# A change to a kernel

A Trainium2 kernel in Tile. Each change is traced through the code before it is run; then its result is given, and at the end why.

## The inputs

From the reference program:

~~~python
kernel_name = 'mk_conv_seq_d2_conv_nhwc64_633ae2'
~~~

The reference program's inputs, by name, type and shape:

~~~text
x: float32 [8, 128, 128, 64]
L0_conv_w_q: float32 [64, 8]
L0_conv_b_q: float32 [8]
L0_conv_w_k: float32 [64, 8]
L0_conv_b_k: float32 [8]
L0_conv_w_v: float32 [64, 64]
L0_conv_b_v: float32 [64]
L0_conv_gamma: float32 [1]
L1_conv_g1: float32 [64]
L1_conv_b1: float32 [64]
L1_conv_g2: float32 [64]
L1_conv_b2: float32 [64]
L1_conv_w_te: float32 [64, 128]
L1_conv_b_te: float32 [128]
L1_conv_w_fc: float32 [256, 256]
L1_conv_b_fc: float32 [256]
L1_conv_w_tp: float32 [128, 64]
L1_conv_b_tp: float32 [64]
L1_conv_w_fe: float32 [64, 128]
L1_conv_b_fe: float32 [128]
L1_conv_w_dw: float32 [3, 3, 1, 128]
L1_conv_b_dw: float32 [128]
L1_conv_w_fp: float32 [128, 64]
L1_conv_b_fp: float32 [64]
~~~

## The kernel

This version passes the check below.

~~~python
from contextlib import ExitStack
import numpy as np
import concourse.bass as bass
import concourse.tile as tile
from concourse import mybir
from concourse._compat import with_exitstack
from concourse.masks import make_identity
F32 = mybir.dt.float32
BF16 = mybir.dt.bfloat16
I32 = mybir.dt.int32
AF = mybir.ActivationFunctionType
ALU = mybir.AluOpType
AX = mybir.AxisListType
PSUM = bass.MemoryType.PSUM
DRAM = bass.MemoryType.DRAM
P = 128
C = 64
D8 = 8
HID = 128
R = 32
NBLK = P // R
NEG = -1.0e30
EPS = 1e-3
GROUPS = [[0, 64]] + [list(range(k, min(k + 4, 64))) for k in range(1, 64, 4)]
CH = 8
LN = 16
def dft_tables():
    n = np.arange(P)
    kw = np.arange(64)
    ang = 2.0 * np.pi * (np.outer(n, kw) % P) / P
    rw = np.stack([np.cos(ang), -np.sin(ang)], axis=2)
    rw[:, 0, 1] = np.where(n % 2 == 0, 1.0, -1.0)
    rw = rw.reshape(P, P)
    full = 2.0 * np.pi * (np.outer(n, n) % P) / P
    cos, sin = np.cos(full), np.sin(full)
    k = np.arange(64)
    back = 2.0 * np.pi * (np.outer(k, n) % P) / P
    re = 2.0 * np.cos(back) / P
    re[0] = 1.0 / P
    im = -2.0 * np.sin(back) / P
    im[0] = np.where(n % 2 == 0, 1.0, -1.0) / P
    idw = np.concatenate([re, im], axis=0)
    out = np.concatenate([rw, cos, sin, -sin, cos / P, sin / P, -sin / P, idw], axis=1)
    return np.ascontiguousarray(out.astype(np.float32))
TBL_W = 8 * P
def attention(tc, nc, x, w_q, b_q, w_k, b_k, w_v, b_v, gamma, x2):
    NB = x.shape[0]
    with ExitStack() as ctx:
        const = ctx.enter_context(tc.tile_pool(name="a_const", bufs=1))
        xpool = ctx.enter_context(tc.tile_pool(name="a_x", bufs=8))
        p2 = ctx.enter_context(tc.tile_pool(name="a_p2", bufs=2))
        p4 = ctx.enter_context(tc.tile_pool(name="a_p4", bufs=4))
        ps = ctx.enter_context(tc.tile_pool(name="a_ps", bufs=4, space=PSUM))
        ident = const.tile([P, P], F32, tag="ident", name="ident")
        make_identity(nc, ident)
        identb = const.tile([P, P], BF16, tag="identb", name="identb")
        nc.vector.tensor_copy(identb, ident)
        negb = const.tile([P, P], BF16, tag="negb", name="negb")
        nc.vector.tensor_scalar_mul(negb, ident, NEG)
        wq = const.tile([P, 32], F32, tag="wq", name="wq")
        wk = const.tile([P, 32], F32, tag="wk", name="wk")
        bq = const.tile([P, 1], F32, tag="bq", name="bq")
        bk = const.tile([P, 8], F32, tag="bk", name="bk")
        wv = const.tile([P, C], F32, tag="wv", name="wv")
        bv = const.tile([P, C], F32, tag="bv", name="bv")
        gam = const.tile([P, 1], F32, tag="gam", name="gam")
        nc.gpsimd.memset(wq, 0.0)
        nc.gpsimd.memset(wk, 0.0)
        nc.gpsimd.memset(bq, 0.0)
        bk1 = const.tile([P, 1], F32, tag="bk1", name="bk1")
        nc.gpsimd.memset(bk1, 0.0)
        nc.sync.dma_start(out=gam, in_=gamma.unsqueeze(0).to_broadcast([P, 1]))
        for s in range(2):
            nc.sync.dma_start(out=wq[64 * s : 64 * s + 64, 0:D8], in_=w_q)
            nc.sync.dma_start(out=wk[64 * s : 64 * s + 64, 0:D8], in_=w_k)
            nc.sync.dma_start(out=wv[64 * s : 64 * s + 64, :], in_=w_v)
        nc.sync.dma_start(out=bv, in_=b_v.unsqueeze(0).to_broadcast([P, C]))
        for q in range(4):
            nc.sync.dma_start(out=bq[32 * q : 32 * q + D8, :], in_=b_q.unsqueeze(1))
            nc.sync.dma_start(out=bk1[32 * q : 32 * q + D8, :], in_=b_k.unsqueeze(1))
        nc.vector.tensor_copy(bk, bk1.to_broadcast([P, 8]))
        for q in range(4):
            nc.sync.dma_start(out=bk[32 * q + D8 : 32 * q + 2 * D8, :], in_=ident[0:D8, 0:D8])
        nc.vector.tensor_scalar_mul(wv, wv, gam)
        nc.vector.tensor_scalar_mul(bv, bv, gam)
        yh = const.tile([P, P, C + 1], F32, tag="yh", name="yh")
        vbuf = []
        for n in range(3):
            v = const.tile([P, R, C + 1], F32, tag="v%d" % n, name="v")
            nc.gpsimd.memset(v[:, :, C : C + 1], 1.0)
            vbuf.append(v)
        mbuf = []
        for n in range(3):
            m = const.tile([P, 4, 32], F32, tag="m%d" % n, name="m")
            nc.gpsimd.memset(m, 0.0)
            mbuf.append(m)
        class Block:
            def __init__(self, n, xb):
                self.xb = xb
                self.pad = mbuf[n % 3]
                self.mneg = self.pad[:, :, D8 : 2 * D8]
                self.v = vbuf[n % 3]
                self.qt = p2.tile([P, 8, P], F32, tag="qt", name="qt")
                self.kt = p2.tile([P, 8, P], F32, tag="kt", name="kt")
                self.att = {}
            def turn(self):
                self.xts = []
                for t in range(2):
                    tp = ps.tile([P, 8, P], F32, tag="ps", name="tp")
                    for j in range(8):
                        r = 2 * (8 * t + j)
                        nc.tensor.transpose(
                            tp[:, j, :], self.xb[:, r : r + 2, :].rearrange("p s c -> p (s c)"), ident
                        )
                    xt = p4.tile([P, 8, P], F32, tag="xt", name="xt", bufs=3)
                    nc.scalar.copy(xt, tp)
                    self.xts.append(xt)
            def queries(self):
                for w_, t_ in ((wq, self.qt), (wk, self.kt)):
                    pq = ps.tile([P, 2, 4, P], F32, tag="ps", name="pq")
                    for q in range(4):
                        for s in range(2):
                            rows = slice(64 * s, 64 * s + 64)
                            nc.tensor.matmul(
                                pq[32 * q : 32 * q + 32, s, :, :], lhsT=w_[rows, :],
                                rhs=self.xts[q // 2][rows, 4 * (q % 2) : 4 * (q % 2) + 4, :],
                                start=True, stop=True,
                            )
                    dst = t_.rearrange("p (j s) w -> p s j w", s=2)
                    if w_ is wq:
                        nc.scalar.activation(dst, pq, AF.Identity, bias=bq)
                    else:
                        b_ = bk.rearrange("p (j s) -> p s j", s=2).unsqueeze(3).to_broadcast([P, 2, 4, P])
                        nc.vector.tensor_tensor(dst, pq, b_, ALU.add)
            def values(self, t):
                vps = ps.tile([P, 2, 8, C], F32, tag="ps", name="vps")
                for j in range(8):
                    for z in (slice(0, 64), slice(64, 128)):
                        for s in range(2):
                            rows = slice(64 * s, 64 * s + 64)
                            nc.tensor.matmul(
                                vps[z, s, j, :], lhsT=self.xts[t][rows, j, z], rhs=wv[rows, :], start=True, stop=True
                            )
                nc.vector.tensor_tensor(
                    self.v[:, 16 * t : 16 * t + 16, 0:C].rearrange("p (j s) c -> p s j c", s=2), vps,
                    bv.unsqueeze(1).unsqueeze(1).to_broadcast([P, 2, 8, C]), ALU.add,
                )
            def shift(self, mt):
                nc.tensor.transpose(mt, self.pad.rearrange("p q i -> p (q i)"), ident)
                nc.vector.tensor_tensor(self.qt, self.qt, mt.unsqueeze(1).to_broadcast([P, 8, P]), ALU.add)
            def attend(self, a, k, y, extra=None):
                yp = ps.tile([P, 2, 512], F32, tag="ps", name="yp")
                yq = yp[:, :, 0 : 4 * (C + 1)].rearrange("p q (j c) -> p q j c", c=C + 1)
                att = self.att.pop((a, k))
                for q in range(2):
                    for j in range(4):
                        r = 16 * k + 8 * q + 4 * a + j
                        for z in (slice(0, 64), slice(64, 128)):
                            nc.tensor.matmul(
                                yq[z, q, j, :], lhsT=att[:, q, j, z], rhs=self.v[:, r, :], start=True, stop=True
                            )
                if extra is not None:
                    extra(yp)
                dst = y.rearrange("p (k q a j) c -> p k q a j c", k=2, q=2, a=2)[:, k, :, a, :, :]
                nc.scalar.copy(dst, yq)
        def energies(a, k, new, old, masked):
            jobs = []
            if new is not None:
                e1 = ps.tile([P, 2, 4, P], F32, tag="ps", name="e1")
                jobs += [(e1, q, 2 * k + q, new.qt, new.kt, False) for q in range(2)]
            if old is not None:
                e2 = ps.tile([P, 2, 4, P], F32, tag="ps", name="e2")
                jobs += [(e2, q, 2 * (1 - k) + q, old.kt, old.qt, masked) for q in range(2)]
                if masked:
                    for q in range(2):
                        nc.tensor.matmul(
                            e2[:, q, :, :], lhsT=negb, rhs=identb.unsqueeze(1).to_broadcast([P, 4, P]),
                            start=True, stop=False,
                        )
            for j in range(4):
                for e, q, quad, left, right, msk in jobs:
                    rows = slice(32 * quad, 32 * quad + 32)
                    nc.tensor.matmul(
                        e[:, q, j, :], lhsT=left[rows, 4 * a + j, :], rhs=right[rows, 4 * a + j, :],
                        start=not msk, stop=j == 3 or not msk,
                    )
            if new is not None:
                nc.vector.tensor_reduce(
                    new.mneg[:, 2 * k : 2 * k + 2, 4 * a : 4 * a + 4],
                    e1, AX.X, ALU.max, negate=True,
                )
            if old is not None:
                att = p4.tile([P, 2, 4, P], F32, tag="att", name="att", bufs=5)
                nc.scalar.activation(att, e2, AF.Exp)
                old.att[a, 1 - k] = att
        tasks = [(b, way, blk) for b in range(NB) for way in "HW" for blk in range(NBLK)]
        loaded = {}
        state = {}
        img = {}
        later = []
        class Image:
            pass
        def fetch(n):
            if n >= len(tasks):
                return
            b, way, blk = tasks[n]
            xb = loaded[n] = xpool.tile([P, R, C], F32, tag="xb", name="xb")
            lo = blk * R
            if way == "H":
                nc.sync.dma_start(out=xb, in_=x[b, :, lo : lo + R, :])
            else:
                nc.sync.dma_start(out=xb, in_=x[b, lo : lo + R, :, :].rearrange("h w c -> w h c"))
        def begin(n):
            b, way, blk = tasks[n]
            if way == "H":
                if blk == 0:
                    o = img[b] = Image()
                    o.mh = p2.tile([P, P], F32, tag="mh", name="mh")
                    o.mdt = p2.tile([P, 2, P], F32, tag="mdt", name="mdt")
            state[n] = Block(n, loaded.pop(n))
        def target(n):
            b, way, blk = tasks[n]
            o = img[b]
            if way == "H":
                state[n].y = yh[:, blk * R : blk * R + R, :]
            else:
                state[n].y = p2.tile([P, R, C + 1], F32, tag="yw", name="yw", bufs=3)
        def factors(n):
            b, way, blk = tasks[n]
            s, o = state[n], img[b]
            if way == "H":
                nc.vector.tensor_copy(o.mh[:, blk * R : blk * R + R].rearrange("p (q i) -> p q i", q=4), s.mneg)
                return
            mh, mw = o.mdt[:, 0, blk * R : blk * R + R].rearrange("p (q i) -> p q i", q=4), s.mneg
            t = s.t = p2.tile([P, 5, R], F32, tag="tsm", name="tsm")
            nc.gpsimd.tensor_tensor(t[:, 0, :].rearrange("p (q i) -> p q i", q=4), mh, mw, ALU.subtract)
            nc.scalar.activation(t[:, 1, :], t[:, 0, :], AF.Relu)
            nc.scalar.activation(t[:, 2, :], t[:, 0, :], AF.Relu, scale=-1.0)
            nc.scalar.activation(t[:, 1:3, :], t[:, 1:3, :], AF.Exp, scale=-1.0)
        def merge(n):
            b, way, blk = tasks[n]
            s = state.pop(n)
            o = img[b]
            if way == "H":
                if blk == NBLK - 1:
                    tp = ps.tile([P, 2, 512], F32, tag="ps", name="tpm")
                    nc.tensor.transpose(tp[:, 0, 0:P], o.mh, ident)
                    nc.tensor.transpose(tp[:, 1, 0:P], yh[:, :, C], ident)
                    nc.scalar.copy(o.mdt, tp[:, :, 0:P])
                    later.extend((lambda c0=c0: across(o, c0)) for c0 in range(0, C, 8))
                return
            later.append(lambda: divide(s, o, blk))
            later.extend((lambda i=i: combine(s, o, blk, i)) for i in range(0, R, 8))
            later.append(lambda: nc.gpsimd.dma_start(out=x2[b][:, blk * R : blk * R + R, :], in_=s.xb))
        def across(o, c0):
            tp = ps.tile([P, 8, P], F32, tag="ps", name="tpy")
            for c in range(8):
                nc.tensor.transpose(tp[:, c, :], yh[:, :, c0 + c], ident)
            nc.scalar.copy(yh[:, :, c0 : c0 + 8], tp.rearrange("p c h -> p h c"))
        def divide(s, o, blk):
            y, t = s.y, s.t
            dh, dw = o.mdt[:, 1, blk * R : blk * R + R], y[:, :, C]
            nc.gpsimd.tensor_tensor(t[:, 3, :], dh, t[:, 1, :], ALU.mult)
            nc.gpsimd.tensor_tensor(t[:, 4, :], dw, t[:, 2, :], ALU.mult)
            nc.gpsimd.tensor_tensor(t[:, 0, :], t[:, 3, :], t[:, 4, :], ALU.add)
            nc.vector.reciprocal(t[:, 0, :], t[:, 0, :])
            nc.gpsimd.tensor_tensor(
                t[:, 1:3, :], t[:, 1:3, :], t[:, 0, :].unsqueeze(1).to_broadcast([P, 2, R]), ALU.mult
            )
        def combine(s, o, blk, i):
            xv = s.xb[:, i : i + 8, :]
            for k, part in ((1, yh[:, blk * R + i : blk * R + i + 8, 0:C]), (2, s.y[:, i : i + 8, 0:C])):
                nc.gpsimd.tensor_tensor(
                    part, part, s.t[:, k, i : i + 8].unsqueeze(2).to_broadcast([P, 8, C]), ALU.mult
                )
                nc.gpsimd.tensor_tensor(xv, xv, part, ALU.add)
        def flush(n):
            for _ in range(n):
                if later:
                    later.pop(0)()
        for n in range(3):
            fetch(n)
        N = len(tasks)
        E = mybir.EngineType
        with tc.manual_schedule(engines={E.PE, E.Activation, E.DVE, E.Pool}):
            for n in range(-1, N + 1):
                fetch(n + 4)
                new = old = last = None
                masked = False
                if n + 1 < N:
                    begin(n + 1)
                    new = state[n + 1]
                    new.turn()
                if 0 <= n < N:
                    old = state[n]
                    masked = tasks[n][1] == "H"
                    moved = lambda yp: old.shift(yp[:, 0, 384:512])
                if n >= 1:
                    last = state[n - 1]
                    last.attend(1, 1, last.y, moved if old is not None else None)
                elif old is not None:
                    moved(ps.tile([P, 2, 512], F32, tag="ps", name="mt"))
                if new is not None:
                    new.queries()
                flush(1)
                if last is not None:
                    last.attend(1, 0, last.y)
                    merge(n - 1)
                if old is not None:
                    factors(n)
                if new is not None:
                    new.values(0)
                flush(2)
                if new is not None or old is not None:
                    for k in range(2):
                        energies(0, k, new, old, masked)
                flush(1)
                if new is not None:
                    new.values(1)
                flush(2)
                if old is not None:
                    target(n)
                    old.attend(0, 1, old.y)
                    old.attend(0, 0, old.y)
                flush(1)
                if new is not None or old is not None:
                    for k in range(2):
                        energies(1, k, new, old, masked)
                flush(2)
            flush(len(later))
def mixer(tc, nc, x2, tbl, prm, out):
    NB = out.shape[0]
    (g1, b1, g2, b2, w_te, b_te, w_fc, b_fc, w_tp, b_tp, w_fe, b_fe, w_dw, b_dw, w_fp, b_fp) = prm
    HW = float(P * P)
    with ExitStack() as ctx:
        const = ctx.enter_context(tc.tile_pool(name="m_const", bufs=1))
        ps_f = ctx.enter_context(tc.tile_pool(name="m_psf", bufs=2, space=PSUM))
        ps_m = ctx.enter_context(tc.tile_pool(name="m_psm", bufs=4, space=PSUM))
        ident = const.tile([P, P], F32, tag="ident", name="m_ident")
        make_identity(nc, ident)
        tb = const.tile([P, TBL_W], F32, tag="tb", name="tb")
        nc.sync.dma_start(out=tb, in_=tbl)
        rw, cos, sin, nsin, cosn, sinn, nsinn, idw = (tb[:, P * i : P * i + P] for i in range(8))
        wplus = const.tile([P, 2 * HID], F32, tag="wplus", name="wplus")
        wminus = const.tile([P, 2 * HID], F32, tag="wminus", name="wminus")
        dc = const.tile([1, 2 * HID], F32, tag="dc", name="dc")
        bfc = const.tile([P, 2], F32, tag="bfc", name="bfc")
        wtp = const.tile([P, C], F32, tag="wtp", name="wtp")
        wtpn = const.tile([P, C], F32, tag="wtpn", name="wtpn")
        btp = const.tile([1, C], F32, tag="btp", name="btp")
        e0 = const.tile([1, P], F32, tag="e0", name="e0")
        wfe = const.tile([P, 2, HID], F32, tag="wfe", name="wfe")
        bfe = const.tile([P, 1], F32, tag="bfe", name="bfe")
        wdw = const.tile([P, 9], F32, tag="wdw", name="wdw")
        bdw = const.tile([P, 1], F32, tag="bdw", name="bdw")
        wfp = const.tile([P, C], F32, tag="wfp", name="wfp")
        bfp = const.tile([P, C], F32, tag="bfp", name="bfp")
        with tc.tile_pool(name="m_prep", bufs=1) as prep:
            wte = prep.tile([C, HID], F32, tag="wte", name="wte")
            wfc = prep.tile([P, 2, 2 * HID], F32, tag="wfc", name="wfc")
            col = prep.tile([C, 4], F32, tag="col", name="col")
            bte = prep.tile([P, 1], F32, tag="bte", name="bte")
            bfe0 = prep.tile([P, 1], F32, tag="bfe0", name="bfe0")
            wfr = prep.tile([C, HID], F32, tag="wfr", name="wfr")
            nc.sync.dma_start(out=wte, in_=w_te)
            nc.sync.dma_start(out=wfc, in_=w_fc.rearrange("(s p) d -> p s d", p=P))
            for n, v in enumerate((g1, b1, g2, b2)):
                nc.sync.dma_start(out=col[:, n : n + 1], in_=v.unsqueeze(1))
            nc.sync.dma_start(out=bte, in_=b_te.unsqueeze(1))
            nc.sync.dma_start(out=bfe0, in_=b_fe.unsqueeze(1))
            nc.sync.dma_start(out=wfr, in_=w_fe)
            nc.sync.dma_start(out=bfc, in_=b_fc.rearrange("(s p) -> p s", p=P))
            nc.sync.dma_start(out=wtp, in_=w_tp)
            nc.sync.dma_start(out=btp, in_=b_tp.unsqueeze(0))
            nc.sync.dma_start(out=wdw, in_=w_dw.rearrange("a b o d -> d (a b o)"))
            nc.sync.dma_start(out=bdw, in_=b_dw.unsqueeze(1))
            nc.sync.dma_start(out=wfp, in_=w_fp)
            nc.sync.dma_start(out=bfp, in_=b_fp.unsqueeze(0).to_broadcast([P, C]))
            nc.gpsimd.memset(wfe, 0.0)
            cen = prep.tile([C, C], F32, tag="cen", name="cen")
            nc.vector.tensor_scalar(cen, ident[0:C, 0:C], -1.0 / C, None, ALU.add)
            nc.gpsimd.memset(e0, 0.0)
            nc.gpsimd.memset(e0[:, 0:1], HW)
            nc.vector.tensor_scalar_mul(wtpn, wtp, -0.5)
            nc.vector.tensor_scalar_mul(wtp, wtp, 0.5)
            pv = ps_m.tile([P, 2], F32, tag="mm", name="pv")
            nc.tensor.matmul(pv[:, 0:1], lhsT=wte, rhs=col[:, 1:2], start=True, stop=True)
            nc.tensor.matmul(pv[:, 1:2], lhsT=wfr, rhs=col[:, 3:4], start=True, stop=True)
            u = prep.tile([P, 1], F32, tag="u", name="u")
            nc.vector.tensor_scalar(u, pv[:, 0:1], bte, HW, ALU.add, ALU.mult)
            nc.vector.tensor_scalar(bfe, pv[:, 1:2], bfe0, None, ALU.add)
            nc.vector.tensor_scalar_mul(wfr, wfr, col[:, 2:3])
            pf = ps_m.tile([P, HID], F32, tag="mm", name="pf")
            for s in range(2):
                nc.tensor.matmul(pf[64 * s : 64 * s + 64, :], lhsT=cen, rhs=wfr, start=True, stop=True)
                nc.vector.tensor_copy(wfe[64 * s : 64 * s + 64, s, :], pf[64 * s : 64 * s + 64, :])
            pd = ps_m.tile([1, 2 * HID], F32, tag="mm", name="pd")
            nc.tensor.matmul(pd, lhsT=u, rhs=wfc[:, 0, :], start=True, stop=True)
            nc.vector.tensor_copy(dc, pd)
            nc.vector.tensor_scalar_mul(wte, wte, col[:, 0:1])
            pt = ps_m.tile([P, C], F32, tag="mm", name="pt")
            nc.tensor.matmul(pt, lhsT=wte, rhs=cen, start=True, stop=True)
            wtt = prep.tile([P, C], F32, tag="wtt", name="wtt")
            nc.vector.tensor_copy(wtt, pt)
            pw = ps_m.tile([P, 2 * HID], F32, tag="mm", name="pw")
            for s in range(2):
                nc.tensor.matmul(
                    pw[64 * s : 64 * s + 64, :], lhsT=wtt, rhs=wfc[:, s, :], start=True, stop=True
                )
            nc.vector.tensor_copy(wplus, pw)
            nc.vector.tensor_copy(wminus[0:64, :], pw[0:64, :])
            nc.vector.tensor_scalar_mul(wminus[64:128, :], pw[64:128, :], -1.0)
        xp = ctx.enter_context(tc.tile_pool(name="m_x", bufs=2))
        big = ctx.enter_context(tc.tile_pool(name="m_big", bufs=2))
        p2 = ctx.enter_context(tc.tile_pool(name="m_p2", bufs=2))
        def statistics(st, x, h):
            rows = x[:, h : h + LN, :]
            sq = p2.tile([P, LN, C], F32, tag="sq", name="sq")
            nc.scalar.activation(sq, rows, AF.Square)
            nc.vector.tensor_reduce(st[:, 0, h : h + LN], rows, AX.X, ALU.add)
            nc.vector.tensor_reduce(st[:, 1, h : h + LN], sq, AX.X, ALU.add)
        def root(st, lo, hi):
            s, q, t = (st[:, n, lo:hi] for n in range(3))
            nc.vector.tensor_tensor(t, s, s, ALU.mult)
            nc.vector.tensor_scalar(q, q, 1.0 / C, EPS, ALU.mult, ALU.add)
            nc.vector.scalar_tensor_tensor(out=q, in0=t, scalar=-1.0 / (C * C), in1=q, op0=ALU.mult, op1=ALU.add)
            nc.vector.tensor_single_scalar(t.bitcast(I32), q.bitcast(I32), 1, op=ALU.logical_shift_right)
            nc.vector.tensor_scalar(s.bitcast(I32), t.bitcast(I32), -1, 0x5F3759DF, ALU.mult, ALU.add)
            nc.vector.tensor_scalar_mul(q, q, -0.5)
            for _ in range(3):
                nc.vector.tensor_tensor(t, s, s, ALU.mult)
                nc.vector.tensor_tensor(t, t, q, ALU.mult)
                nc.vector.scalar_tensor_tensor(out=s, in0=t, scalar=1.5, in1=s, op0=ALU.add, op1=ALU.mult)
            return s
        images = {}
        def load(b):
            x = xp.tile([P, P, C], F32, tag="x1", name="x1")
            for h in range(0, P, 32):
                nc.sync.dma_start(out=x[:, h : h + 32, :], in_=x2[b][:, h : h + 32, :])
            images[b] = {"x": x}
        def measure(b):
            load(b)
            im = images[b]
            im["st"] = p2.tile([P, 3, P], F32, tag="st1", name="st1")
            yield
            for h in range(0, P, LN):
                statistics(im["st"], im["x"], h)
                yield
            root(im["st"], 0, P)
            yield
        def scale(b):
            im = images[b]
            xn = im["xn"] = big.tile([P, C, P], F32, tag="big", name="xn")
            for h in range(0, P, LN):
                nc.gpsimd.tensor_tensor(
                    xn[:, :, h : h + LN].rearrange("p c h -> p h c"), im["x"][:, h : h + LN, :],
                    im["st"][:, 0, h : h + LN].unsqueeze(2).to_broadcast([P, LN, C]), ALU.mult,
                )
                yield
        def along_w(b):
            im = images[b]
            im["at"] = big.tile([P, P, C], F32, tag="big", name="at")
            for c0 in range(0, C, 4):
                aps = ps_m.tile([P, 4, P], F32, tag="mm", name="aps")
                for c in range(4):
                    nc.tensor.matmul(aps[:, c, :], lhsT=im["xn"][:, c0 + c, :], rhs=rw, start=True, stop=True)
                dst = im["at"][:, :, c0 : c0 + 4].rearrange("p k c -> p c k")
                if (c0 // 4) % 2:
                    nc.scalar.copy(dst, aps)
                else:
                    nc.vector.tensor_copy(dst, aps)
                if c0 % 8 == 4:
                    yield
        def along_h(im, g):
            at = im["at"].rearrange("p (k t) c -> p k t c", t=2)
            fps = ps_m.tile([P, 4, P], F32, tag="mm", name="fps")
            for n, k in enumerate(g):
                if k % 64 == 0:
                    a = at[:, 0, k // 64, :]
                    nc.tensor.matmul(fps[0:64, n, :], lhsT=a, rhs=cos, start=True, stop=True)
                    nc.tensor.matmul(fps[64:128, n, :], lhsT=a, rhs=nsin, start=True, stop=True)
                    continue
                re, im_ = at[:, k, 0, :], at[:, k, 1, :]
                nc.tensor.matmul(fps[0:64, n, :], lhsT=re, rhs=cos, start=True, stop=False)
                nc.tensor.matmul(fps[64:128, n, :], lhsT=im_, rhs=cos, start=True, stop=False)
                nc.tensor.matmul(fps[0:64, n, :], lhsT=im_, rhs=sin, start=False, stop=True)
                nc.tensor.matmul(fps[64:128, n, :], lhsT=re, rhs=nsin, start=False, stop=True)
            f = p2.tile([P, 4, P], F32, tag="f", name="f")
            nc.scalar.copy(f[:, 0 : len(g), :], fps[:, 0 : len(g), :])
            return f
        def channels(g, f):
            n = len(g) * P
            fv = f.rearrange("p k h -> p (k h)")[:, 0:n]
            gs = []
            for half in range(2):
                ps = ps_f.tile([P, 2, 512], F32, tag="fc", name="fcps")
                cols = slice(half * HID, half * HID + HID)
                for sgn, w in enumerate((wplus, wminus)):
                    mean = g[0] == 0
                    nc.tensor.matmul(ps[:, sgn, 0:n], lhsT=w[:, cols], rhs=fv, start=True, stop=not mean)
                    if mean:
                        nc.tensor.matmul(
                            ps[:, sgn, 0:1], lhsT=dc[:, cols], rhs=ident[0:1, 0:1], start=False, stop=True
                        )
                gl = p2.tile([P, 2, 512], F32, tag="gl%d" % half, name="gl")
                nc.scalar.activation(gl[:, :, 0:n], ps[:, :, 0:n], AF.Gelu, bias=bfc[:, half : half + 1])
                nc.gpsimd.tensor_tensor(
                    gl[:, 0, 0:n], gl[:, 0, 0:n], gl[:, 1, 0:n], ALU.add if half == 0 else ALU.subtract
                )
                gs.append(gl)
            return gs
        def project(im, g, gr, gi):
            gps = ps_m.tile([P, 4, 2, C], F32, tag="mm", name="gps")
            halves = [(slice(64 * z, 64 * z + 64), 64 * z) for z in range(2)]
            if g[0] == 0:
                parts = (
                    (0, gr, 0, wtp, True, False), (0, gi, P, wtpn, False, False), (0, None, 0, btp, False, True),
                    (1, gi, 0, wtp, True, False), (1, gr, P, wtp, False, True),
                )
                for t, src, o, w, first, last in parts:
                    for z, zo in halves:
                        a = e0[:, z] if src is None else src[:, 0, o + zo : o + zo + 64]
                        nc.tensor.matmul(gps[z, 0, t, :], lhsT=a, rhs=w, start=first, stop=last)
                k0, n = 0, 1
            else:
                k0, n = g[0], len(g)
                for j in range(n):
                    for t, src in enumerate((gr, gi)):
                        for z, zo in halves:
                            o = j * P + zo
                            nc.tensor.matmul(
                                gps[z, j, t, :], lhsT=src[:, 0, o : o + 64], rhs=wtp, start=True, stop=True
                            )
            if "gt" not in im:
                im["gt"] = big.tile([P, C, 2, 64], F32, tag="big", name="gt")
            nc.scalar.copy(im["gt"][:, :, :, k0 : k0 + n].rearrange("p c t k -> p k t c"), gps[:, 0:n, :, :])
        def middle(b):
            im = images[b]
            pend_fc, pend_tp = None, None
            for g in GROUPS + [None, None]:
                nxt = (g, along_h(im, g)) if g is not None else None
                if pend_tp is not None:
                    gg, (gr, gi) = pend_tp
                    project(im, gg, gr, gi)
                pend_tp = (pend_fc[0], channels(*pend_fc)) if pend_fc is not None else None
                pend_fc = nxt
                yield
        def back(b):
            im = images[b]
            ahead = None
            for c0 in list(range(0, C, 4)) + [None]:
                nxt = (c0, inverse_h(im["gt"], c0)) if c0 is not None else None
                if ahead is not None:
                    inverse_w(im["x"], *ahead)
                ahead = nxt
                yield
        def inverse_h(gt, c0):
            yps = ps_m.tile([P, 4, P], F32, tag="mm", name="yps")
            for c in range(4):
                gr, gi = gt[:, c0 + c, 0, :], gt[:, c0 + c, 1, :]
                nc.tensor.matmul(yps[0:64, c, :], lhsT=gr, rhs=cosn, start=True, stop=False)
                nc.tensor.matmul(yps[64:128, c, :], lhsT=gi, rhs=cosn, start=True, stop=False)
                nc.tensor.matmul(yps[0:64, c, :], lhsT=gi, rhs=nsinn, start=False, stop=True)
                nc.tensor.matmul(yps[64:128, c, :], lhsT=gr, rhs=sinn, start=False, stop=True)
            ys = p2.tile([P, 4, P], F32, tag="ys", name="ys")
            nc.scalar.copy(ys, yps)
            return ys
        def inverse_w(x, c0, ys):
            dps = ps_m.tile([P, 4, P], F32, tag="mm", name="dps")
            nc.tensor.matmul(
                dps.rearrange("p c h -> p (c h)"), lhsT=idw, rhs=ys.rearrange("p c h -> p (c h)"),
                start=True, stop=True,
            )
            xv = x[:, :, c0 : c0 + 4].rearrange("p h c -> p c h")
            nc.vector.tensor_tensor(xv, dps, xv, ALU.add)
        def mlp(b):
            x = images.pop(b)["x"]
            st = p2.tile([P, 3, P], F32, tag="st2", name="st2", bufs=1)
            def expand(k, prev):
                xc = p2.tile([P, CH, C], F32, tag="xc", name="xc")
                rows = slice(k * CH, k * CH + CH)
                nc.gpsimd.tensor_tensor(
                    xc, x[:, rows, :], st[:, 0, rows].unsqueeze(2).to_broadcast([P, CH, C]), ALU.mult
                )
                tp = ps_m.tile([P, 4, P], F32, tag="mm", name="tpn")
                for j in range(4):
                    nc.tensor.transpose(
                        tp[:, j, :], xc[:, 2 * j : 2 * j + 2, :].rearrange("p s c -> p (s c)"), ident
                    )
                xt = p2.tile([P, 4, P], F32, tag="xtn", name="xtn")
                nc.scalar.copy(xt, tp)
                h2 = p2.tile([P, CH + 3, P + 2], F32, tag="h2", name="h2")
                nc.gpsimd.memset(h2[:, :, 0:1], 0.0)
                nc.gpsimd.memset(h2[:, :, P + 1 : P + 2], 0.0)
                if k == 0:
                    nc.gpsimd.memset(h2[:, 0:2, :], 0.0)
                else:
                    nc.scalar.copy(h2[:, 0:2, 1 : P + 1], prev[:, CH : CH + 2, 1 : P + 1])
                if k == P // CH - 1:
                    nc.gpsimd.memset(h2[:, CH + 2 : CH + 3, :], 0.0)
                for s in range(2):
                    hp = ps_m.tile([P, 4, P], F32, tag="mm", name="hp")
                    nc.tensor.matmul(
                        hp.rearrange("p j w -> p (j w)"), lhsT=wfe[:, s, :],
                        rhs=xt.rearrange("p j w -> p (j w)"), start=True, stop=True,
                    )
                    nc.scalar.activation(
                        h2[:, 2 : CH + 2, :].rearrange("p (j s) w -> p s j w", s=2)[:, s, :, 1 : P + 1],
                        hp, AF.Identity, bias=bfe,
                    )
                return h2
            def shrink(k, h2):
                last = k == P // CH - 1
                for i0, i1 in ([(1, CH)] if k == 0 else [(0, CH), (CH, CH + 1)] if last else [(0, CH)]):
                    n = i1 - i0
                    r0 = k * CH - 1 + i0
                    acc = p2.tile([P, CH, P], F32, tag="acc", name="acc")
                    av = acc[:, 0:n, :]
                    for t in range(9):
                        dy, dx = t // 3, t % 3
                        src = h2[:, i0 + dy : i1 + dy, dx : dx + P]
                        if t == 0:
                            nc.scalar.activation(av, src, AF.Identity, bias=bdw, scale=wdw[:, 0:1])
                        else:
                            nc.vector.scalar_tensor_tensor(
                                out=av, in0=src, scalar=wdw[:, t : t + 1], in1=av, op0=ALU.mult, op1=ALU.add
                            )
                    nc.scalar.activation(av, av, AF.Gelu)
                    op = ps_m.tile([P, CH, C], F32, tag="mm", name="op")
                    for i in range(n):
                        for z in (slice(0, 64), slice(64, 128)):
                            nc.tensor.matmul(op[z, i, :], lhsT=acc[:, i, z], rhs=wfp, start=True, stop=True)
                    ot = p2.tile([P, CH, C], F32, tag="ot", name="ot")
                    nc.gpsimd.tensor_tensor(
                        ot[:, 0:n, :], x[:, r0 : r0 + n, :], bfp.unsqueeze(1).to_broadcast([P, n, C]), ALU.add
                    )
                    nc.vector.tensor_tensor(ot[:, 0:n, :], op[:, 0:n, :], ot[:, 0:n, :], ALU.add)
                    nc.sync.dma_start(
                        out=out[b, r0 : r0 + n, :, :].rearrange("h w c -> w h c"), in_=ot[:, 0:n, :]
                    )
            def norm(j):
                for h in range(32 * j, 32 * j + 32, LN):
                    statistics(st, x, h)
                root(st, 32 * j, 32 * j + 32)
            norm(0)
            yield
            prev = expand(0, None)
            yield
            for k in range(P // CH):
                if k % 4 == 0 and k < 12:
                    norm(k // 4 + 1)
                h2 = expand(k + 1, prev) if k + 1 < P // CH else None
                shrink(k, prev)
                prev = h2
                yield
        def beside(main, side):
            gen, n = main
            other, m = side
            done = 0
            for i, _ in enumerate(gen):
                while done < (i + 1) * m // n:
                    next(other, None)
                    done += 1
            return other
        def finish(gen):
            for _ in gen:
                pass
        finish(measure(0))
        finish(scale(0))
        for b in range(NB + 1):
            side = mlp(b - 1) if b > 0 else iter(())
            if b == NB:
                finish(side)
                break
            beside((along_w(b), 8), (side, 2))
            beside((middle(b), 19), (side, 16))
            finish(side)
            norms = []
            if b + 1 < NB:
                norms = [measure(b + 1), scale(b + 1)]
            def both():
                for n in norms:
                    yield from n
            rest = both()
            beside((back(b), 17), (rest, 18))
            finish(rest)
@with_exitstack
def attention_mixer_kernel(ctx: ExitStack, tc: tile.TileContext, x, w_q, b_q, w_k, b_k, w_v, b_v, gamma, *rest):
    nc = tc.nc
    *prm, tbl, out = rest
    NB = x.shape[0]
    dram = ctx.enter_context(tc.tile_pool(name="dram", bufs=1, space=DRAM))
    x2 = [dram.tile([P, P, C], F32, tag="x2_%d" % b, name="x2_%d" % b) for b in range(NB)]
    attention(tc, nc, x, w_q, b_q, w_k, b_k, w_v, b_v, gamma, x2)
    mixer(tc, nc, x2, tbl, prm, out)
_INS = [
    "x", "L0_conv_w_q", "L0_conv_b_q", "L0_conv_w_k", "L0_conv_b_k", "L0_conv_w_v", "L0_conv_b_v", "L0_conv_gamma",
    "L1_conv_g1", "L1_conv_b1", "L1_conv_g2", "L1_conv_b2", "L1_conv_w_te", "L1_conv_b_te", "L1_conv_w_fc",
    "L1_conv_b_fc", "L1_conv_w_tp", "L1_conv_b_tp", "L1_conv_w_fe", "L1_conv_b_fe", "L1_conv_w_dw", "L1_conv_b_dw",
    "L1_conv_w_fp", "L1_conv_b_fp",
]
def build(inputs):
    import concourse.bacc as bacc
    nc = bacc.Bacc("TRN2", target_bir_lowering=False, num_devices=1)
    arrays, args = {}, []
    named = [(n, inputs[n]) for n in _INS] + [("dft", dft_tables())]
    for name, a in named:
        a = np.ascontiguousarray(a)
        arrays[f"in_{name}_dram"] = a
        args.append(nc.dram_tensor(f"in_{name}_dram", a.shape, mybir.dt.from_np(a.dtype), kind="ExternalInput").ap())
    args.append(nc.dram_tensor("out_0_dram", inputs["x"].shape, F32, kind="ExternalOutput").ap())
    with tile.TileContext(nc) as tc:
        attention_mixer_kernel(tc, *args)
    return nc, arrays
def kernel(**inputs):
    from concourse.bass_utils import run_bass_kernel_spmd
    nc, arrays = build(inputs)
    r = run_bass_kernel_spmd(nc, [arrays], core_ids=[0])
    return r.results[0]["out_0_dram"]
~~~

## The check

Each version is built for the chip and then run in the instruction-level simulator with its race detector on. The run must end, and the outputs must be finite and agree with the reference within bounds. A version can fail by a data race, a semaphore race, a deadlock, NaN or inf, wrong values, a read of memory that it has not written, or a refusal by the build. The simulator fills memory that was never written with NaN and refuses most reads of bytes that still belong to an earlier tile. Tile gives a tile its slot at its first write; tiles of one tag take their slots in the order in which the code first writes them, while other ready work may be reordered; a deadlock over slots is found when the kernel is built.

## Change 1, to the kernel above

~~~diff
--- before.py
+++ after.py
@@ -334,8 +334,8 @@
     HW = float(P * P)
     with ExitStack() as ctx:
         const = ctx.enter_context(tc.tile_pool(name="m_const", bufs=1))
-        ps_f = ctx.enter_context(tc.tile_pool(name="m_psf", bufs=2, space=PSUM))
-        ps_m = ctx.enter_context(tc.tile_pool(name="m_psm", bufs=4, space=PSUM))
+        ps_c = ctx.enter_context(tc.tile_pool(name="m_psc", bufs=1, space=PSUM))
+        ps_m = ctx.enter_context(tc.tile_pool(name="m_psm", bufs=6, space=PSUM))
         ident = const.tile([P, P], F32, tag="ident", name="m_ident")
         make_identity(nc, ident)
         tb = const.tile([P, TBL_W], F32, tag="tb", name="tb")
@@ -349,7 +349,13 @@
         wtpn = const.tile([P, C], F32, tag="wtpn", name="wtpn")
         btp = const.tile([1, C], F32, tag="btp", name="btp")
         e0 = const.tile([1, P], F32, tag="e0", name="e0")
-        wfe = const.tile([P, 2, HID], F32, tag="wfe", name="wfe")
+        wfe = const.tile([P, HID], F32, tag="wfe", name="wfe")
+        wlow = const.tile([P, HID], F32, tag="wlow", name="wlow")
+        wupp = const.tile([P, HID], F32, tag="wupp", name="wupp")
+        wout = const.tile([P, HID], F32, tag="wout", name="wout")
+        edge = const.tile([1, 2, HID], F32, tag="edge", name="edge")
+        ones = const.tile([1, P], F32, tag="ones", name="ones")
+        nc.gpsimd.memset(ones, 1.0)
         bfe = const.tile([P, 1], F32, tag="bfe", name="bfe")
         wdw = const.tile([P, 9], F32, tag="wdw", name="wdw")
         bdw = const.tile([P, 1], F32, tag="bdw", name="bdw")
@@ -376,7 +382,11 @@
             nc.sync.dma_start(out=bdw, in_=b_dw.unsqueeze(1))
             nc.sync.dma_start(out=wfp, in_=w_fp)
             nc.sync.dma_start(out=bfp, in_=b_fp.unsqueeze(0).to_broadcast([P, C]))
-            nc.gpsimd.memset(wfe, 0.0)
+            wrow = prep.tile([P, 3, HID], F32, tag="wrow", name="wrow")
+            for n in range(3):
+                nc.sync.dma_start(
+                    out=wrow[:, n, :], in_=w_dw[n, 1, :, :].to_broadcast([P, HID])
+                )
             cen = prep.tile([C, C], F32, tag="cen", name="cen")
             nc.vector.tensor_scalar(cen, ident[0:C, 0:C], -1.0 / C, None, ALU.add)
             nc.gpsimd.memset(e0, 0.0)
@@ -393,7 +403,19 @@
             pf = ps_m.tile([P, HID], F32, tag="mm", name="pf")
             for s in range(2):
                 nc.tensor.matmul(pf[64 * s : 64 * s + 64, :], lhsT=cen, rhs=wfr, start=True, stop=True)
-                nc.vector.tensor_copy(wfe[64 * s : 64 * s + 64, s, :], pf[64 * s : 64 * s + 64, :])
+            nc.vector.tensor_copy(wfe, pf)
+            lo, hi = slice(0, 64), slice(64, 128)
+            for w, rows, n in ((wlow, lo, 1), (wlow, hi, 2), (wupp, lo, 0), (wupp, hi, 1), (wout, lo, 2), (wout, hi, 0)):
+                nc.vector.tensor_tensor(w[rows, :], wfe[rows, :], wrow[rows, n, :], ALU.mult)
+            bm = prep.tile([P, 3], F32, tag="bm", name="bm")
+            nc.vector.tensor_scalar(bm, wdw[:, 1:9:3], bfe, None, ALU.mult)
+            for n in range(3):
+                nc.vector.tensor_tensor(bdw, bdw, bm[:, n : n + 1], ALU.add)
+            nc.vector.tensor_scalar_mul(bm, bm, -1.0)
+            for n in range(2):
+                pe = ps_m.tile([1, HID], F32, tag="mm", name="pe")
+                nc.tensor.matmul(pe, lhsT=bm[:, 2 * n : 2 * n + 1], rhs=ident, start=True, stop=True)
+                nc.vector.tensor_copy(edge[:, n, :], pe)
             pd = ps_m.tile([1, 2 * HID], F32, tag="mm", name="pd")
             nc.tensor.matmul(pd, lhsT=u, rhs=wfc[:, 0, :], start=True, stop=True)
             nc.vector.tensor_copy(dc, pd)
@@ -415,7 +437,7 @@
         p2 = ctx.enter_context(tc.tile_pool(name="m_p2", bufs=2))
         def statistics(st, x, h):
             rows = x[:, h : h + LN, :]
-            sq = p2.tile([P, LN, C], F32, tag="sq", name="sq")
+            sq = p2.tile([P, LN, C], F32, tag="kb4", name="sq", bufs=3)
             nc.scalar.activation(sq, rows, AF.Square)
             nc.vector.tensor_reduce(st[:, 0, h : h + LN], rows, AX.X, ALU.add)
             nc.vector.tensor_reduce(st[:, 1, h : h + LN], sq, AX.X, ALU.add)
@@ -493,17 +515,15 @@
             fv = f.rearrange("p k h -> p (k h)")[:, 0:n]
             gs = []
             for half in range(2):
-                ps = ps_f.tile([P, 2, 512], F32, tag="fc", name="fcps")
+                gl = p2.tile([P, 2, 512], F32, tag="gl%d" % half, name="gl")
                 cols = slice(half * HID, half * HID + HID)
                 for sgn, w in enumerate((wplus, wminus)):
+                    ps = ps_m.tile([P, 512], F32, tag="mm", name="fcps")
                     mean = g[0] == 0
-                    nc.tensor.matmul(ps[:, sgn, 0:n], lhsT=w[:, cols], rhs=fv, start=True, stop=not mean)
+                    nc.tensor.matmul(ps[:, 0:n], lhsT=w[:, cols], rhs=fv, start=True, stop=not mean)
                     if mean:
-                        nc.tensor.matmul(
-                            ps[:, sgn, 0:1], lhsT=dc[:, cols], rhs=ident[0:1, 0:1], start=False, stop=True
-                        )
-                gl = p2.tile([P, 2, 512], F32, tag="gl%d" % half, name="gl")
-                nc.scalar.activation(gl[:, :, 0:n], ps[:, :, 0:n], AF.Gelu, bias=bfc[:, half : half + 1])
+                        nc.tensor.matmul(ps[:, 0:1], lhsT=dc[:, cols], rhs=ident[0:1, 0:1], start=False, stop=True)
+                    nc.scalar.activation(gl[:, sgn, 0:n], ps[:, 0:n], AF.Gelu, bias=bfc[:, half : half + 1])
                 nc.gpsimd.tensor_tensor(
                     gl[:, 0, 0:n], gl[:, 0, 0:n], gl[:, 1, 0:n], ALU.add if half == 0 else ALU.subtract
                 )
@@ -587,45 +607,76 @@
                     nc.tensor.transpose(
                         tp[:, j, :], xc[:, 2 * j : 2 * j + 2, :].rearrange("p s c -> p (s c)"), ident
                     )
-                xt = p2.tile([P, 4, P], F32, tag="xtn", name="xtn")
-                nc.scalar.copy(xt, tp)
+                xt = p2.tile([P, 5, P], F32, tag="xtn", name="xtn")
+                nc.scalar.copy(xt[:, 1:5, :], tp)
+                if k == 0:
+                    nc.gpsimd.memset(xt[:, 0, :], 0.0)
+                else:
+                    nc.gpsimd.tensor_copy(xt[:, 0, :], prev[1][:, 4, :])
                 h2 = p2.tile([P, CH + 3, P + 2], F32, tag="h2", name="h2")
                 nc.gpsimd.memset(h2[:, :, 0:1], 0.0)
                 nc.gpsimd.memset(h2[:, :, P + 1 : P + 2], 0.0)
                 if k == 0:
                     nc.gpsimd.memset(h2[:, 0:2, :], 0.0)
                 else:
-                    nc.scalar.copy(h2[:, 0:2, 1 : P + 1], prev[:, CH : CH + 2, 1 : P + 1])
+                    nc.scalar.copy(h2[:, 0:2, 1 : P + 1], prev[0][:, CH : CH + 2, 1 : P + 1])
                 if k == P // CH - 1:
                     nc.gpsimd.memset(h2[:, CH + 2 : CH + 3, :], 0.0)
+                hps = [ps_m.tile([P, 4, P], F32, tag="mm", name="hp") for _ in range(2)]
                 for s in range(2):
-                    hp = ps_m.tile([P, 4, P], F32, tag="mm", name="hp")
-                    nc.tensor.matmul(
-                        hp.rearrange("p j w -> p (j w)"), lhsT=wfe[:, s, :],
-                        rhs=xt.rearrange("p j w -> p (j w)"), start=True, stop=True,
-                    )
+                    rows = slice(64 * s, 64 * s + 64)
+                    nc.tensor.matmul(hps[s], lhsT=wfe[rows, :], rhs=xt[rows, 1:5, :], start=True, stop=True)
+                for s in range(2):
                     nc.scalar.activation(
                         h2[:, 2 : CH + 2, :].rearrange("p (j s) w -> p s j w", s=2)[:, s, :, 1 : P + 1],
-                        hp, AF.Identity, bias=bfe,
-                    )
-                return h2
-            def shrink(k, h2):
+                        hps[s], AF.Identity, bias=bfe,
+                    )
+                return h2, xt
+            def middle_taps(cps, xt, k):
+                lo, hi = slice(0, 64), slice(64, 128)
+                for g in range(2):
+                    i = 4 * g
+                    nc.tensor.matmul(
+                        cps[:, i : i + 4 : 2, :], lhsT=wupp, rhs=xt[:, 2 * g : 2 * g + 2, :], start=True, stop=False
+                    )
+                    nc.tensor.matmul(
+                        cps[:, i + 1 : i + 4 : 2, :], lhsT=wlow, rhs=xt[:, 2 * g + 1 : 2 * g + 3, :],
+                        start=False, stop=False,
+                    )
+                if k == 0:
+                    nc.tensor.matmul(cps[:, 1, :], lhsT=edge[:, 0, :], rhs=ones, start=False, stop=False)
+                for g in range(2):
+                    i, o = 4 * g, 4 - 4 * g
+                    nc.tensor.matmul(
+                        cps[:, i : i + 4 : 2, :], lhsT=wout[lo, :], rhs=xt[lo, 2 * g + 1 : 2 * g + 3, :],
+                        start=False, stop=g == 1,
+                    )
+                    nc.tensor.matmul(
+                        cps[:, o + 1 : o + 4 : 2, :], lhsT=wout[hi, :], rhs=xt[hi, 2 - 2 * g : 4 - 2 * g, :],
+                        start=False, stop=g == 1,
+                    )
+            def shrink(k, prev):
+                h2, xt = prev
                 last = k == P // CH - 1
                 for i0, i1 in ([(1, CH)] if k == 0 else [(0, CH), (CH, CH + 1)] if last else [(0, CH)]):
                     n = i1 - i0
                     r0 = k * CH - 1 + i0
-                    acc = p2.tile([P, CH, P], F32, tag="acc", name="acc")
-                    av = acc[:, 0:n, :]
-                    for t in range(9):
+                    cps = ps_c.tile([P, CH, P], F32, tag="cv", name="cps")
+                    if i0 < CH:
+                        middle_taps(cps, xt, k)
+                        cv = cps[:, i0:i1, :]
+                    else:
+                        cv = cps[:, 0:1, :]
+                        nc.tensor.matmul(cps[:, 0, :], lhsT=wupp, rhs=xt[:, 4, :], start=True, stop=False)
+                        nc.tensor.matmul(cps[:, 0, :], lhsT=edge[:, 1, :], rhs=ones, start=False, stop=True)
+                    for t in (0, 2, 3, 5, 6, 8):
                         dy, dx = t // 3, t % 3
-                        src = h2[:, i0 + dy : i1 + dy, dx : dx + P]
-                        if t == 0:
-                            nc.scalar.activation(av, src, AF.Identity, bias=bdw, scale=wdw[:, 0:1])
-                        else:
-                            nc.vector.scalar_tensor_tensor(
-                                out=av, in0=src, scalar=wdw[:, t : t + 1], in1=av, op0=ALU.mult, op1=ALU.add
-                            )
-                    nc.scalar.activation(av, av, AF.Gelu)
+                        nc.vector.scalar_tensor_tensor(
+                            out=cv, in0=h2[:, i0 + dy : i1 + dy, dx : dx + P], scalar=wdw[:, t : t + 1], in1=cv,
+                            op0=ALU.mult, op1=ALU.add,
+                        )
+                    acc = p2.tile([P, CH, P], F32, tag="kb4", name="acc", bufs=3)
+                    nc.scalar.activation(acc[:, 0:n, :], cv, AF.Gelu, bias=bdw)
                     op = ps_m.tile([P, CH, C], F32, tag="mm", name="op")
                     for i in range(n):
                         for z in (slice(0, 64), slice(64, 128)):
~~~

### Trace

1. The hunks.
- Pools: `ps_f` (2 slots of 2 banks) goes. `ps_c` (bufs=1, tag "cv") is new, and `ps_m` "mm" goes from 4 to 6 slots.
- Constants: `wfe` becomes [128,128]. New are `wlow`, `wupp`, `wout`, `edge` [1,2,128] and `ones` [1,128].
- Prep: `wrow` [128,3,128] is loaded from `w_dw[n,1]`, the `wfe` memset goes, `bm` and `edge` are built, and `bdw` is altered.
- `sq` moves to tag "kb4", bufs=3.
- `channels`: one [128,512] "mm" tile per sign.
- `expand`: `xt` is [128,5,128], `hps` is two "mm" tiles, and the matmuls have K=64.
- `middle_taps` is new. `shrink` accumulates in `cps` [128,8,128], and `acc` moves to "kb4".

2. Space. The largest "mm" tile is 512 fp32, one bank, so 6 banks. `cps` is 4096 bytes, 2 banks. The total is 8 of 8.
SBUF growth per partition: `wfe` −512, three weights +1536, `edge` +1024, `ones` +512, `xtn` +1024. `sq` and `acc` had 4×4096 and now share 3×4096, −4096. The net is −512, so the budget shrinks. `wrow` lives in `prep`, which closes before the large pools open.

3. Prep values.
- `pf` holds the centred, scaled `w_fe` in both halves, and both matmuls are written before `tensor_copy(wfe, pf)`.
- `w_dw[n,1,:,:]` has shape [1,128], by the "a b o d" rearrange, and is broadcast on the source side.
- The six products write both halves of all three weights. Both inputs use the same `rows`, so the start partitions match.
- `wdw[:, 1:9:3]` is columns 1, 4, 7, the dx=1 taps.
- `bfe` is written earlier by `tensor_scalar(bfe, pv[:, 1:2], ...)`. `bdw` gains Σ w·bfe, then `bm` is negated.
- `edge[0]` = −w(dy=0)·bfe from column 0, and `edge[1]` = −w(dy=2)·bfe from column 2. `ones` is set by its memset.

4. Row arithmetic. Slot 1+j of `xt` holds image rows 8k+2j (partitions 0–63) and 8k+2j+1 (64–127). Slot 0 holds 8k−2 and 8k−1. `cps` row i is image row 8k−1+i. Are all three taps present?
- Even i=2m: `wupp` on slot m gives lo×dy0 (row 8k+2m−2) and hi×dy1 (row 8k+2m−1, the centre). `wout[lo]`, which is dy2, on slot m+1 gives row 8k+2m. For g=0, rows 0 and 2 use slots 0,1 then 1,2. For g=1, rows 4 and 6 use slots 2,3 then 3,4.
- Odd i=2m+1: `wlow` on slot m+1 gives lo×dy1 (centre 8k+2m) and hi×dy2. `wout[hi]`, which is dy0, needs slot m. For g=0, o=4, rows 5 and 7 use slots 2:4. For g=1, o=0, rows 1 and 3 use slots 0:2.
- k=0: slot 0 is zeroed by memset, row 1 is image row 0, and `edge[0]` removes the absent dy0 bias.
- k=7: slot 0 is `prev[1][:, 4, :]`, image rows 54 and 55.
- k=15, second pass: image row 127 takes `wupp` on slot 4 (rows 126, 127), and `edge[1]` removes dy2. The `h2` rows are 8+dy, and row 10 is zeroed.
The sums agree with the old nine taps.

5. Written-bits. Rows 0–3 are bank A and rows 4–7 are bank B. The first matmul of g has `start=True`. The Trainium skill, page "PSUM — Partial Sum Buffer", states that this clears the bits of the whole bank on the quadrants written, here all four, and that a strided output sets bits only on its own columns. The `wlow` matmul with `start=False` therefore overwrites the odd rows. Later matmuls add. The start in bank B leaves bank A alone. In the k=15 second pass only row 0 is written and read. All 8 rows are written in `middle_taps`, so `cv` reads no stale byte.
The group flags need a count too. At g=1, the stop for bank B is on the lo matmul, its last write. The stop for bank A is on the hi matmul, also its last write.

6. Row tiles. The same page states that TensorE writes from different row tiles into one bank at the same time collide. The order of TensorE writes is:
- M1, M2: full K, bank A.
- M3, M4: full K, bank B.
- ME (k=0 only): K=1, rows from 0, bank A.
- M5: rows 0–63, bank A.
- M6: rows 64–127, bank B.
- M7: rows 0–63, bank B.
- M8: rows 64–127, bank A.
M5 with M6 and M7 with M8 sit in different banks. Do M6 and M7? M6 at g=0 writes `cps[:, 5:8:2]`, bytes 2560–4095, from row tile 64. The next instruction, M7 at g=1, writes `cps[:, 4:8:2]`, bytes 2048–3583, from row tile 0. Both are in bank B, on all 128 partitions.
The Trainium skill, page "TensorE: Matmul & The Clock Gate", states that matmuls in distinct row groups run concurrently, starting about 4 ns apart. They start and end in program order, but their writes overlap in time. M6 streams 256 columns, so M7 starts while M6 is still writing.
Tile gives two TensorE instructions queue order only, which does not cover row tiles, and here both share the single tile `cps`. M6 and M7 address disjoint rows, so no data dependency lies between them. No printed line places a wait there, and all their inputs are ready beforehand. M5 and M8 share bank A from opposite row tiles in the same way, two instructions apart. The first `shrink(0, prev)` meets this bank conflict.

7. `hps`. The two K=64 matmuls use row tiles 0 and 64 but write two live tiles, so they land in separate banks. Each is read by its own activation. Six slots cover `tp`, both `hps` and `op`.

8. The taps on VectorE. `in0` is in SBUF, and `in1` and `out` are fp32 PSUM. That is one PSUM tensor input and a 4-byte write, both legal. The Gelu on ScalarE reads `cv` after the last tap, a dependency on one tile. With bufs=1, the next `cps` waits for that Gelu, which depends on nothing later.

9. Slots. `xtn` has 2 slots. `expand(k+1)` reads `xt_k` while writing `xt_{k+1}`, and `xt_{k+2}` needs `shrink(k)` finished, which is written earlier. In "kb4", each `sq` and `acc` has its readers written directly after its write, so 3 slots cannot form a cycle. In `channels`, both halves of `gl` are written over 0:n before the GpSimd combine. The `dc` matmul keeps partitions from 0 and adds on column 0, whose bit the start matmul set.

10. Weighing. Space, slots, bits and values close. The open fault is step 6: consecutive matmuls M6 and M7 write bank B of `cps` from row tiles 64 and 0 with only queue order between them, on every `middle_taps` call. Nothing earlier stops the build or the run. The forecast is a PSUM bank conflict reported as a race. A pass would need the detector to treat queue order as sufficient.

Verdict before the run: it fails with a data race (chance of passing: 30 in 100).

### Result

The version failed with a data race.

~~~text
PsumBankConflict: PSUM bank conflict (core 0): PE WRITE(cps_21233) and the earlier PE WRITE(cps_21233) both use PSUM bank 1, partitions 0-31, and nothing orders them: the earlier instruction is PE instruction #16487 and engine PE is only synchronized with PE instructions through #16478. PSUM collision: two Tensor Engine matmuls from different row tiles (stationary operands at SBUF partitions 64 and 0, tiling mode 64x128) write the same PSUM bank quadrant (partitions 0-127 and 0-127) without ordering. The PE array runs different row tiles of one tiling mode concurrently; on trn2 this is NRT error 1004 (PSUM_COLLISION) at 4 or more fp32 columns per matmul and silently wrong sums at 1-2 columns.
Prior Instruction I-21240 :  PE Matmult out=[dt.float32@cps_21233_set+640:[[1024, 128], [256, 2], [1, 128]]] in=[dt.float32@xtn_21131_set+41216:[[640, 64], [1, 256]], dt.float32@wout_19453_set+8192:[[128, 64], [1, 128]]] start_tensor_calc=False stop_tensor_calc=False tile_size=(64, 128) tile_position=(64, 0) 
Current Instruction I-21241 :  PE Matmult out=[dt.float32@cps_21233_set+512:[[1024, 128], [256, 2], [1, 128]]] in=[dt.float32@xtn_21131_set+384:[[640, 64], [1, 256]], dt.float32@wout_19453_set:[[128, 64], [1, 128]]] start_tensor_calc=False stop_tensor_calc=True tile_size=(64, 128) tile_position=(0, 0) 
~~~

## Trying a fix

Step 6 found this: I-21240 (offset 640, `cps` row 5, position (64, 0)) is M6, and I-21241 (offset 512, row 4, position (0, 0)) is M7. M5 and M8 share the slip. The repair needs one row tile: zero-padded `wout` halves over all 128 rows.

~~~diff
--- before.py
+++ after.py
@@ -353,5 +353,6 @@
         wlow = const.tile([P, HID], F32, tag="wlow", name="wlow")
         wupp = const.tile([P, HID], F32, tag="wupp", name="wupp")
-        wout = const.tile([P, HID], F32, tag="wout", name="wout")
+        wout = const.tile([P, 2, HID], F32, tag="wout", name="wout")
+        nc.gpsimd.memset(wout, 0.0)
         edge = const.tile([1, 2, HID], F32, tag="edge", name="edge")
         ones = const.tile([1, P], F32, tag="ones", name="ones")
@@ -406,5 +407,8 @@
             nc.vector.tensor_copy(wfe, pf)
             lo, hi = slice(0, 64), slice(64, 128)
-            for w, rows, n in ((wlow, lo, 1), (wlow, hi, 2), (wupp, lo, 0), (wupp, hi, 1), (wout, lo, 2), (wout, hi, 0)):
+            for w, rows, n in (
+                (wlow, lo, 1), (wlow, hi, 2), (wupp, lo, 0), (wupp, hi, 1),
+                (wout[:, 0, :], lo, 2), (wout[:, 1, :], hi, 0),
+            ):
                 nc.vector.tensor_tensor(w[rows, :], wfe[rows, :], wrow[rows, n, :], ALU.mult)
             bm = prep.tile([P, 3], F32, tag="bm", name="bm")
@@ -634,5 +638,4 @@
                 return h2, xt
             def middle_taps(cps, xt, k):
-                lo, hi = slice(0, 64), slice(64, 128)
                 for g in range(2):
                     i = 4 * g
@@ -649,9 +652,9 @@
                     i, o = 4 * g, 4 - 4 * g
                     nc.tensor.matmul(
-                        cps[:, i : i + 4 : 2, :], lhsT=wout[lo, :], rhs=xt[lo, 2 * g + 1 : 2 * g + 3, :],
+                        cps[:, i : i + 4 : 2, :], lhsT=wout[:, 0, :], rhs=xt[:, 2 * g + 1 : 2 * g + 3, :],
                         start=False, stop=g == 1,
                     )
                     nc.tensor.matmul(
-                        cps[:, o + 1 : o + 4 : 2, :], lhsT=wout[hi, :], rhs=xt[hi, 2 - 2 * g : 4 - 2 * g, :],
+                        cps[:, o + 1 : o + 4 : 2, :], lhsT=wout[:, 1, :], rhs=xt[:, 2 - 2 * g : 4 - 2 * g, :],
                         start=False, stop=g == 1,
                     )
~~~

M5 to M8 now contract all 128 partitions, so no two 64-row tiles meet in a `cps` bank. The unused half of each weight is zero and every `xt` slot is fully written and finite, so the sums stand. `wout` grows by 512 bytes per partition, which only uses up the 512 that step 2 found saved. The remaining risk is a fault hidden behind the first `shrink`, in later taps or in the k=15 second pass; step 4's arithmetic speaks against it. Chance of passing: 87 in 100.

The patched version passed the check.

The pass bears out the row tile as the fault and shows that the sums and the space held; the patched version was not run on a chip. It cures the fault: all `cps` matmuls with 64-row operands are gone. It gives up the `wout` halves' chance to run side by side. "The repair needs one row tile" is too strong: even and odd rows of `cps` in separate banks would also serve.

## Why change 1 failed

The rule is from the Trainium skill, page "PSUM — Partial Sum Buffer": different row tiles of one tiling mode may not write one bank × quadrant at once, and software has to keep them apart. Before the change, the taps accumulated in the SBUF tile `acc`, and the zero-padded `wfe` gave full-K matmuls. M6 and M7 each write 256 fp32 columns, above the 4 from which the message gives error 1004, so by the message a chip would meet the fault too (not run).

The trace in hindsight. Step 6 decided it. The doubt in step 10 is settled: the detector does not accept queue order across row tiles of one tiling mode that write one bank and quadrant. Whether M5 and M8 in bank A, with M6 and M7 between them, are a second fault is not shown, as the run stopped at M7; the patched version has no such pair. The arithmetic of step 4 and the written-bits of step 5 were not run to the end in the failing version; the patched version keeps the same rows, slots and start flags, and its outputs agree.

To carry over. When matmuls whose operands cover only part of the 128 rows, from different row tiles of one tiling mode, write into one PSUM tile, list bank, quadrants and row tile for every matmul in issue order, across the loop boundary too. Check that no two row tiles write the same bank and quadrant with only queue order between them.
